# A change to a kernel

A Trainium2 kernel in raw Bass. Each change is traced through the code before it is run; then its result is given, and at the end why.

## The inputs

The reference program's inputs, by name, type and shape:

~~~text
L0_attn_hidden_states: float32 [2, 512, 256]
L0_attn_Wq: float32 [256, 256]
L0_attn_Wk: float32 [256, 64]
L0_attn_Wv: float32 [256, 64]
L0_attn_Wo: float32 [256, 256]
L0_ffn_w_gate_up: float32 [2048, 256]
L0_ffn_w_down: float32 [256, 1024]
L1_attn_W_in: float32 [768, 256]
L1_attn_b_in: float32 [768]
L1_attn_W_out: float32 [256, 256]
L1_attn_b_out: float32 [256]
L1_ffn_router_w: float32 [256, 8]
L1_ffn_gate_w: float32 [8, 256, 512]
L1_ffn_up_w: float32 [8, 256, 512]
L1_ffn_down_w: float32 [8, 512, 256]
~~~

## The kernel

This version passes the check below. Parts that the changes do not touch are left out, as marked.

~~~python
from contextlib import ExitStack
import numpy as np
import concourse.bass as bass
from concourse import mybir
ALU = mybir.AluOpType
ACT = mybir.ActivationFunctionType
F32 = mybir.dt.float32
BF16 = mybir.dt.bfloat16
F32R = mybir.dt.float32r
I32 = mybir.dt.int32
AX = mybir.AxisListType.X
P = 128
B, S, D = 2, 512, 256
TOK = B * S
NT = TOK // P
TB = S // P
KD = D // P
HEADS, KVH, HD = 16, 4, 16
GR = HEADS // KVH
QKH = HEADS + KVH
INTER = 1024
NI = INTER // P
E, EI = 8, 512
KE = EI // P
EW = 2 * KD * EI + KE * D
MT = TOK // P + E - 1
# ... lines 27 to 32 stand in the diff
RW = D + 4
TOKEN_COL, PROB_COL = D, D + 1
XR = TOK // P
# ... lines 36 to 38 left out
QK_AT = 8192 + 2048 + NI * S
WGU_AT = 4096
# ... lines 41 to 44 left out
def const_columns():
    widths = [("ident", P), ("before", P), ("ones", P), ("cos0", TB * 8), ("sin0e", TB * 4), ("sin0o", TB * 4),
# ... lines 47 to 53 left out
def constants():
# ... lines 55 to 65 left out
    put("ident", np.eye(P))
# ... lines 67 to 81 left out
    put("token", p[:, None] + P * np.arange(NT)[None, :])
    return c
def empty_row():
# ... lines 85 to 91 stand in the diff
          "attn_T": .43, "wo": 1.7, "wo_half": 1.7, "rows_T": .43, "logits": 3.4}
    AFTER = .07
    ROWS_MOVED = 3.7
    def __init__(self):
        self.now = {"pe": 0., "act": 0., "dve": 0.}
        self.done = {}
    def needs(self, item):
        kind = item[0]
        if kind == "prob":
            _, n, hh = item
            out = [("exp", GR * n + hh - 2)]
            return out + [("moved", n // TB)] if hh == 0 and n % TB == 0 else out
# ... lines 104 to 107 left out
        if kind in ("gate", "up", "down"):
            bank = {"gate": "bank6", "up": "bank7"}.get(kind, "bank" + str(6 + item[1] % 2))
            return [(bank,)] if item[2] == 0 else []
        if kind == "heads_norm":
            return [("oTs", item[1]), ("misc",)]
        if kind == "max_rows":
            return [("parts", item[1]), ("misc",)]
        if kind in ("stack_T", "attn_T", "wo", "rows_T", "logits"):
# ... lines 116 to 122 left out
    def run(self, item):
        kind = item[0]
        if kind in self.PE:
            self.now["pe"] = self.start(item) + self.PE[kind]
        t = self.now["pe"]
        if kind == "prob":
            self.other("act", .48, ("exp", GR * item[1] + item[2]), t)
        elif kind == "score":
            self.other("dve", .6, ("max", item[1]), t)
        elif kind == "gate" and item[2]:
            self.other("act", .48, ("tanh",), t)
        elif kind == "up":
            self.other("dve", .6, ("bank7",) if item[2] else ("bank6",), t if item[2] else self.done[("tanh",)])
        elif kind == "down" and item[2] == NI - 1:
            self.other("act", .27, ("tanh",), t)
            self.other("dve", .34, ("bank" + str(6 + item[1] % 2),), self.done[("tanh",)])
        elif kind == "heads_out":
            self.other("dve", .6, ("oTs", item[1]), t)
        elif kind == "max_parts":
            self.other("dve", .85, ("parts", item[1]))
        elif kind == "max_rows":
            self.other("act", .48, ("misc",), t)
            self.done[("moved", item[1])] = self.now["act"] + self.ROWS_MOVED
        elif kind in ("heads_norm", "wo"):
            self.other("dve", {"heads_norm": .8, "wo": 1.3}[kind], ("misc",), t)
        elif kind in ("stack_T", "attn_T", "rows_T", "logits"):
            self.other("act", {"stack_T": .9, "logits": .1}.get(kind, .48), ("misc",), t)
        elif kind == "round":
            self.other("act", .48, ("rounded",))
        elif kind == "norm_apply":
            self.other("act", 2., ("norm",))
        elif kind in ("slots", "norm_sums", "norm_root"):
            self.other("dve", {"slots": .55, "norm_sums": 1.2, "norm_root": .7}[kind], (kind,))
def attention_plan():
    fill = []
    for b in range(B):
        for i in range(NI):
            fill += [("gate", b * NI + i, k) for k in range(KD)] + [("up", b * NI + i, k) for k in range(KD)]
        for j in range(TB):
            fill += [("down", b * TB + j, i) for i in range(NI)]
    cost = {"gate": 3, "up": 3, "down": 2}
    total = sum(cost[f[0]] for f in fill)
    spent = 0
    after = {}
# ... lines 167 to 177 left out
    for step, h, stage in ((17, 2, ("attn_T", 0, 0)), (18, 0, ("attn_T", 0, 1)), (18, 2, ("wo", 0, 0)), (19, 1, ("wo", 0, 1)),
# ... lines 179 to 181 left out
                           (21, 2, ("rows_T", 0, 0)), (22, 0, ("rows_T", 0, 1)), (22, 2, ("logits", 0))):
# ... lines 183 to 186 left out
    qkv1 = [("qkv1", j, part) for j in range(TB) for part in range(3)]
    end = [("heads_out", UNITS - 1), qkv1[0], ("heads_norm", UNITS - 1), qkv1[1], ("routing_start",), ("attn_T", last, 1), qkv1[2],
           ("wo", last, 0), ("norm_sums", last, 0), ("wo", last, 1), ("norm_sums", last, 1),
           *[("norm_root", last, stage) for stage in range(4)], ("norm_apply", last), *qkv1[3:],
           ("rows_T", last, 0), ("rows_T", last, 1), ("rope1", 0), ("logits", last)]
    plan = []
    def early(n):
        nonlocal spent
        for _ in range(n):
            f = fill.pop(0)
            spent += cost[f[0]]
            plan.append(f)
    early(2 * KD)
    plan += [("stack_T", 0, c) for c in (8, 0, 1, 9, 2, 3, 4, 5, 6, 7)]
    for m in range(16):
        plan.append(("score", m))
        if m in (7, 11):
            early(1)
    plan += [("max_parts", 0)]
    early(2)
    plan += [("max_rows", 0)]
    early(4)
    start = spent
    clock = Clock()
    def put(item, pace):
        nonlocal spent
        while fill and (spent < pace - SLACK or spent < pace + AHEAD and clock.start(item) > clock.now["pe"] + 0.1
                        and clock.start(fill[0]) < clock.start(item) - 0.1):
            f = fill.pop(0)
            spent += cost[f[0]]
            clock.run(f)
            plan.append(f)
        clock.run(item)
        plan.append(item)
    for n in range(STEPS):
        u, t = divmod(n, TB)
        due_from, due_to = (16 * ((n + 1) // TB + 1) + m for m in SCORES_OF[(n + 1) % TB])
        scores = [("score", m) for m in range(due_from, due_to) if m < 16 * UNITS]
        if n == 0:
            scores = [("score", 16 + m) for m in range(SCORES_OF[1][1])]
        for hh in range(GR):
            pace = start + (total - start) * (GR * n + hh + 1) / (GR * STEPS)
            items = [("prob", n, hh)]
            if hh == 1 and n > 0:
                items.append(("values", n - 1))
            cut = -(-len(scores) // (GR - hh))
            items += scores[:cut]
            scores = scores[cut:]
            if u + 1 < UNITS and (t, hh) == (TB - 1, 0):
                items.append(("max_rows", u + 1))
            if u + 1 < UNITS and (t, hh) == (TB - 2, 2):
                items.append(("max_parts", u + 1))
            for item in items + after.pop((n, hh), []):
                put(item, pace)
    plan += fill
    fill = []
    plan += [("values", STEPS - 1)] + end
    assert not after
    assert not fill
    return plan
def side_work(i):
    return {0: [("norm", 1)], 1: [("sum", 1)], 2: [("branch", 2)], 3: [("branch", 3)]}.get(i, [])
def two_gated_blocks(nc, x_in, wqkv_in, wo_in, wgu_in, wdn_in, win_in, bin_in, wout_in, bout_in,
                     router_in, experts_in, const_in, empty_in, out):
    cols, cwidth = const_columns()
    plan = attention_plan()
# ... lines 253 to 255 left out
    with ExitStack() as ctx:
# ... lines 257 to 260 left out
        def two_views(name, shape, parts):
            with nc.sbuf_tensor(name, shape, F32) as whole:
                pass
            assert sum(words for words, _ in parts) == int(np.prod(shape[1:]))
            return [whole] + [sb(f"{name}_{n}", [P, words], dt) for n, (words, dt) in enumerate(parts)]
# ... lines 266 to 269 left out
        Wm, _, x_high1, _ = two_views("experts", [P, E * EW], [(QK_AT, F32), (KD * S, F32R), (E * EW - QK_AT - KD * S, F32)])
        Sa, _, w_low_words, _ = two_views("shared", [P, 10240], [(WGU_AT, F32), (2 * KD * INTER, F32R), (10240 - WGU_AT - 2 * KD * INTER, F32)])
# ... lines 272 to 280 left out
        tanh_g = sb("tanh_g", [P, 2, 512])
        gated = sb("gated", [P, 2, 512])
# ... lines 283 to 307 left out
        onehot = before_tile(0, -1)
        ident = const("ident")
# ... lines 310 to 318 left out
        hT = in_experts(NI * S).rearrange("p (i s) -> p i s", i=NI)
# ... lines 320 to 331 left out
        wdn = Sa[:, 8192:10240].rearrange("p (i n) -> p i n", i=NI)
# ... lines 333 to 355 left out
        ps = ctx.enter_context(nc.psum_tensor("ps", [P, 8, 512], F32))
        misc = ps[:, 5, :]
        miscb = misc.bitcast(BF16)
        x_in_s = [sem(f"x_loaded{b}") for b in range(B)]
        names = ("acol_psum acol_ready act_step attn_T_ready branch_free branch_psum branch_ready const_loaded "
                 "cos1 counts down_ready down_tanh dve_step e_down e_gate e_gated e_h e_tanh e_up end_free exp_done first_part "
                 "experts_here gate_free gate_ready heads_T heads_copied hmT_ready hm_T identb_ready ksum_sq "
                 "kv_ready kv_summed late_loaded layer1_loaded norm_ready qkv1_copied bias_added w_high_ready w_low_ready x_high_ready x_low_ready logits max_done misc_free mparts_ready mrow_psum  onehot "
                 "out_ready parts_done parts_in pool_step prob_ready product_done product_ready qT_psum qT_ready qk_copied qkv1_psum "
                 "qkv1_ready qkv_psum results_stored rope_q rows_T rows_norm scattered score_ready slots "
                 "slots_copied slots_emptied stack_T stack_copied stack_copied2 std_ready tanh_done tile_experts "
                 "up_free up_ready v_copied values_done vone wdn_loaded wgu_loaded wo_loaded wo_ready "
                 "wqkv_loaded wsc_ready x1_part xnT_psum xnT_ready xsT_ready xs_T y_half y_ready y_tanh ").split()
        s = {n: sem(n) for n in names}
# ... lines 370 to 374 left out
        out_sem = [sem(f"out_stored{q}") for q in range(NT // 2)]
        block = ctx.enter_context(nc.Block())
        def score_at(m):
            u, r = divmod(m, 16)
            return u // KVH, u % KVH, r // TB, r % TB
        bank_use = {}
        uses = {6: 0, 7: 0}
        misc_use = {}
        end_bank = {("attn_T", B - 1, 1): 2, ("wo", B - 1, 0): 0, ("wo", B - 1, 1): 1, ("rows_T", B - 1, 0): 0, ("rows_T", B - 1, 1): 1,
                    ("logits", B - 1): 2}
        end_use = {it: n for n, it in enumerate(end_bank)}
        for it in plan:
            if it in end_bank:
                continue
            if it[0] in ("gate", "up") and it[2] == 0:
                b_ = 6 if it[0] == "gate" else 7
            elif it[0] == "down" and it[2] == 0:
                b_ = 6 + it[1] % 2
            elif it[0] in ("max_rows", "heads_norm", "attn_T", "wo", "rows_T", "logits") or it[:2] == ("stack_T", 1):
                misc_use[it] = len(misc_use)
                continue
            else:
                continue
            bank_use[it[:2]] = (b_, uses[b_])
            uses[b_] += 1
        def place(it):
            if it in end_bank:
                return ps[:, end_bank[it], :], s["end_free"], end_use[it] + 1
            return misc, s["misc_free"], misc_use[it] + 1
        branch_bank = (7, 6, 7, 7)
        q_bank = (0, 1, 2, 5)
        def biased(j):
            return j + 1 if j < 1 else j
        def qkv1_bank(j):
            lo = 6 if j % 2 == 0 else 3
            return ps[:, lo:lo + 2, :]
        free_sem = {6: s["gate_free"], 7: s["up_free"]}
        stack_order = [it[2] for it in plan if it[:2] == ("stack_T", 0)]
        stack_bank = (4, 5, 2, 3)
        def stacked(b, c, n):
            src = ps[0:KS, stack_bank[n % 4] if b == 0 else 5, :].bitcast(BF16)
            dst = qs[0:KS, b, 2 * c:2 * c + 2, :] if c < 8 else ks[0:KS, b, 2 * c - 16:2 * c - 14, :]
# ... lines 417 to 428 left out
        def prepare(b, stage, eng, ops, chain):
# ... lines 430 to 441 left out
            if stage == 0:
# ... lines 443 to 446 left out
                ops.tensor_tensor(ta, rot, angle("cos0", 8, [P, TB, QKH, 8]), ALU.mult)
                ops.tensor_tensor(tbp[:, :, :, :, 0], pair[:, :, :, :, 1], angle("sin0e", 4, shape4), ALU.mult)
                chain(ops.tensor_tensor(tbp[:, :, :, :, 1], pair[:, :, :, :, 0], angle("sin0o", 4, shape4), ALU.mult))
                chain(ops.tensor_tensor(rot, ta, tb, ALU.add))
# ... lines 451 to 484 left out
        def _(sp):
# ... lines 486 to 492 left out
            sp.dma_start(cst[:, early_c:cwidth], const_in[:, early_c:cwidth]).then_inc(s["late_loaded"], 16)
            sp.dma_start(router[:], router_in).then_inc(s["late_loaded"], 16)
            sp.dma_start(xs_dram.rearrange("(i p) d -> p i d", p=P),
                         empty_in.rearrange("p (o d) -> p o d", o=1).to_broadcast([P, MT, RW])).then_inc(s["slots_emptied"], 16)
            for u in range(UNITS):
                b, g = divmod(u, KVH)
                sp.wait_ge(s["misc_free"], misc_use[("max_rows", u)] + 1)
# ... lines 500 to 502 left out
            sp.wait_ge(s["up_ready"], B * NI)
            for dst, src in ((win, win_in), (wout, wout_in), (bin_b, bin_in.partition_broadcast(P)), (bout_b, bout_in.partition_broadcast(P))):
                sp.dma_start(dst, src).then_inc(s["layer1_loaded"], 16)
# ... lines 506 to 511 left out
            for e in range(E):
                if e == late_expert:
                    sp.wait_ge(s["qT_psum"], KD)
                    sp.wait_ge(s["ksum_sq"], 1)
                    sp.wait_ge(s["kv_ready"], 1)
# ... lines 517 to 545 left out
        def _(pool):
# ... lines 547 to 552 left out
            def lower_weights(piece):
                k, lo = weight_pieces[piece]
                pool.wait_ge(s["w_high_ready"], piece + 1)
                w = wgu[:, k, lo:lo + INTER]
                nc.gpsimd.tensor_tensor(w_low(k, lo, lo + INTER), w, w_high(k, lo, lo + INTER).bitcast(F32), ALU.subtract).then_inc(s["w_low_ready"], 1)
            def lower_rows(b):
                for k in range(KD):
                    pool.wait_ge(s["x_high_ready"], KD * b + k + 1)
                    pool.wait_ge(s["qkv_psum"], TB * (b + 1))
                    xk = xnT[:, k, S * b:S * b + S]
                    nc.gpsimd.tensor_tensor(x_low(b, k), xk, x_high(b, k).bitcast(F32), ALU.subtract).then_inc(s["x_low_ready"], 1)
# ... lines 564 to 576 left out
            def key_times_value(b):
                pool.wait_ge(s["rope_q"], b + 1)
                nc.gpsimd.tensor_tensor(kv[:, TB * b:TB * b + TB, :], qkv1[b][:, :, D:2 * D], qkv1[b][:, :, 2 * D:3 * D], ALU.mult
                                        ).then_inc(s["kv_ready"], 1)
            pool.wait_ge(s["qkv1_copied"], 1)
            pool.wait_ge(s["layer1_loaded"], 64)
            nc.gpsimd.tensor_tensor(qkv1[0][:, 1, :], qkv1[0][:, 1, :], bin_b, ALU.add).then_inc(s["bias_added"], 1)
            pool.wait_ge(s["bias_added"], 1)
            key_times_value(0)
            key_norms(0, pool, nc.gpsimd, chain)
            pool.sem_inc(s["norm_ready"], 1)
# ... lines 588 to 614 left out
        def _(act):
# ... lines 616 to 620 left out
            def apply_norm(b):
                act.wait_ge(s["std_ready"], B + b + 1)
                act.wait_ge(s["up_ready"], NI)
# ... lines 624 to 638 left out
            def round_weights(piece):
                k, lo = weight_pieces[piece]
                nc.scalar.activation(w_high(k, lo, lo + INTER), wgu[:, k, lo:lo + INTER], ACT.Copy).then_inc(s["w_high_ready"], 1)
            def round_rows(b, k):
                act.wait_ge(s["xnT_ready"], KD * (b + 1))
                nc.scalar.activation(x_high(b, k), xnT[:, k, S * b:S * b + S], ACT.Copy).then_inc(s["x_high_ready"], 1)
# ... lines 645 to 662 left out
            for it in plan:
                kind = it[0]
                if kind == "qkv1" and it[1:] == (1, 2):
                    act.wait_ge(s["qkv1_psum"], 2)
                    act.wait_ge(s["stack_T"], 10 * B)
                    nc.scalar.activation(qkv1[0][:, 1, :], qkv1_bank(1).rearrange("p a n -> p (a n)")[:, 0:3 * D], ACT.Copy
                                         ).then_inc(s["qkv1_copied"], 1)
# ... lines 670 to 672 left out
                elif kind == "prob":
                    _, n, hh = it
                    act.wait_ge(s["prob_ready"], 4 * n + hh + 1)
                    if n >= 2 and hh == 0:
                        act.wait_ge(s["values_done"], n - 1)
                    nc.scalar.activation(probs[:, n % 2, hh, :], ps[:, 2 + hh % 2, :], ACT.Exp,
                                         scale=float(HD) ** -0.5).then_inc(s["exp_done"], 1)
                elif kind == "stack_T":
                    _, b, c = it
                    n = stack_order.index(c) if b == 0 else 10 + c
                    if b or n % 2 == 0:
                        src, dst = stacked(b, c, n)
                        act.wait_ge(s["stack_T"], n + 1)
                        nc.scalar.activation(dst, src.rearrange("p (h s) -> p h s", h=2), ACT.Copy
                                             ).then_inc(s["misc_free" if b else "stack_copied"], 1)
                elif kind == "norm_apply" and it[1] < B - 1:
                    apply_norm(it[1])
                elif kind == "rows_T":
                    _, b, k = it
                    bank, read, _ = place(it)
                    act.wait_ge(s["rows_T"], KD * b + k + 1)
                    nc.scalar.activation(xnT[:, k, S * b:S * b + S], bank, ACT.Copy).then_inc(read, 1)
                elif kind == "logits":
                    b = it[1]
                    bank, read, _ = place(it)
                    act.wait_ge(s["logits"], b + 1)
                    nc.scalar.activation(small[:, 0, 32 * b:32 * b + 32], bank[:, 0:32], ACT.Exp, scale=-1.0).then_inc(read, 1)
                elif kind == "gate" and it[2] == KD - 1:
                    c = it[1]
                    act.wait_ge(s["gate_ready"], c + 1)
                    if c >= 2:
                        act.wait_ge(s["gate_free"], bank_use[("gate", c - 2)][1] + 1)
                    nc.scalar.activation(tanh_g[:, c % 2, :], ps[:, 6, :], ACT.Tanh, scale=0.5).then_inc(s["tanh_done"], 1)
                elif kind == "down" and it[2] == NI - 1:
                    j = it[1]
                    act.wait_ge(s["down_ready"], j + 1)
                    act.wait_ge(s["up_free"], bank_use[("up", NI * (j // TB) + NI - 1)][1] + 1)
                    if j >= 2:
                        bk, n = bank_use[("down", j - 2)]
                        act.wait_ge(free_sem[bk], n + 1)
                    nc.scalar.activation(gated[:, j % 2, 0:D], ps[:, 6 + j % 2, 0:D], ACT.Tanh, scale=0.25).then_inc(s["down_tanh"], 1)
                elif kind == "max_rows":
                    u = it[1]
                    act.wait_ge(s["mrow_psum"], u + 1)
                    if u >= 2:
                        act.wait_ge(row_sem[u % 2], 48 * (u // 2))
                    nc.scalar.activation(mrow[0:SPLIT * GR, u % 2, :], miscb[0:SPLIT * GR, 0:S], ACT.Copy).then_inc(s["misc_free"], 1)
                elif kind == "attn_T":
# ... lines 721 to 724 left out
                    bank, read, _ = place(it)
                    nc.scalar.activation(anT[:, it[2], :], bank, ACT.Copy).then_inc(read, 1)
# ... lines 727 to 740 left out
            def result_tanh(k):
# ... lines 742 to 744 left out
                nc.scalar.activation(ytanh, ysb[:, k % 2, :], ACT.Tanh).then_inc(s["y_tanh"], 1)
            def tile(i):
# ... lines 747 to 749 left out
                nc.scalar.activation(tanh_g[:, i % 2, :], ps[:, i % 2, :], ACT.Tanh, scale=0.5).then_inc(s["e_tanh"], 1)
# ... lines 751 to 769 left out
        def _(dve):
# ... lines 771 to 802 left out
            nc.vector.tensor_copy(identb[:], ident).then_inc(s["identb_ready"], 1)
# ... lines 804 to 812 left out
            def rope1(b):
# ... lines 814 to 825 left out
                dve.wait_ge(s["bias_added"], 1)
                nc.vector.tensor_tensor(ta, rot, angle("cos1", [P, TB, 2, ROT]), ALU.mult)
                nc.vector.tensor_tensor(tbp[:, :, :, :, 0], pair[:, :, :, :, 1], angle("sin1e", half), ALU.mult)
                chain(nc.vector.tensor_tensor(tbp[:, :, :, :, 1], pair[:, :, :, :, 0], angle("sin1o", half), ALU.mult))
                nc.vector.tensor_tensor(rot, ta, tb, ALU.add).then_inc(s["rope_q"], 1)
# ... lines 831 to 833 left out
            for it in plan:
                kind = it[0]
                if kind == "score":
                    m = it[1]
                    b, g, hh, t = score_at(m)
                    dve.wait_ge(s["score_ready"], m + 1)
                    if m % 16 == 0 and m:
                        dve.wait_ge(s["mparts_ready"], m // 16)
                    nc.vector.tensor_reduce(nmax[:, 4 * t + hh:4 * t + hh + 1], ps[:, m % 2, :], AX, ALU.max,
                                            negate=True).then_inc(s["max_done"], 1)
# ... lines 844 to 853 left out
                elif kind == "norm_sums":
                    _, b, c = it
# ... lines 856 to 861 left out
                elif kind == "max_parts":
                    u = it[1]
                    dve.wait_ge(s["max_done"], 16 * (u + 1))
                    if u:
                        dve.wait_ge(s["mrow_psum"], u)
                    v = nmax[:].rearrange("p (t h) -> p t h", t=TB)
                    r0 = nres[:, 0, :].rearrange("p (t h) -> p t h", t=TB)
                    chain(nc.vector.tensor_copy(mparts[:, :, 0, :], v))
                    chain(nc.vector.tensor_tensor(r0, v, mparts[:, :, 0, :], ALU.subtract))
                    chain(nc.vector.tensor_copy(mparts[:, :, 1, :], r0))
                    nc.vector.tensor_tensor(mparts[:, :, 2, :], r0, mparts[:, :, 1, :], ALU.subtract).then_inc(s["mparts_ready"], 1)
                elif kind == "up" and it[2] == 0:
                    c = it[1]
                    b, i = divmod(c, NI)
                    dve.wait_ge(s["tanh_done"], c + 1)
                    if i < 2 and b:
                        dve.wait_ge(s["down_tanh"], TB * b)
                    nc.vector.scalar_tensor_tensor(gated[:, c % 2, :], tanh_g[:, c % 2, :], 1.0, ps[:, 6, :], ALU.add, ALU.mult
                                                   ).then_inc(s["gate_free"], 1)
                elif kind == "up" and it[2] == KD - 1:
                    c = it[1]
                    b, i = divmod(c, NI)
                    dve.wait_ge(s["gate_free"], bank_use[("gate", c)][1] + 1)
                    dve.wait_ge(s["up_ready"], c + 1)
                    if b and i == 0:
                        dve.wait_ge(s["down_ready"], TB * b)
                    nc.vector.tensor_tensor(hT[:, i, :], gated[:, c % 2, :], ps[:, 7, :], ALU.mult).then_inc(s["up_free"], 1)
                    dve.wait_ge(s["up_free"], bank_use[("up", c)][1] + 1)
                elif kind == "down" and it[2] == NI - 1:
                    j = it[1]
                    dve.wait_ge(s["down_tanh"], j + 1)
                    if j == 0:
                        dve.wait_ge(s["parts_done"], B)
                    bk, n = bank_use[("down", j)]
                    nc.vector.scalar_tensor_tensor(gx[:, j, :], gated[:, j % 2, 0:D], 1.0, ps[:, bk, 0:D], ALU.add, ALU.mult
                                                   ).then_inc(free_sem[bk], 1)
# ... lines 898 to 903 left out
                elif kind == "heads_norm":
# ... lines 905 to 912 left out
                    nc.vector.tensor_tensor(an[:, :, 64 * g:64 * g + 64].rearrange("p t (h c) -> p t h c", h=GR),
                                            o4[:, :, :, 0:HD], r.to_broadcast([P, TB, GR, HD]), ALU.mult).then_inc(s["misc_free"], 1)
                elif kind == "wo":
                    _, b, c = it
# ... lines 917 to 919 left out
                    for a in (0, 1):
                        bk, k_ = bank_use[("down", j + a)]
                        dve.wait_ge(free_sem[bk], k_ + 1)
                    t = gx[:, j:j + 2, :].rearrange("p j n -> p (j n)")
                    xx = x[:, j:j + 2, :].rearrange("p j n -> p (j n)")
                    bank, read, value = place(it)
                    nc.vector.tensor_tensor(t, t, bank, ALU.mult).then_inc(read, 1)
                    dve.wait_ge(read, value)
                    nc.vector.scalar_tensor_tensor(xx, t, 0.25, xx, ALU.mult, ALU.add).then_inc(s["x1_part"], 1)
# ... lines 929 to 932 left out
                elif kind == "routing_start":
                    dve.wait_ge(s["late_loaded"], 32)
# ... lines 935 to 944 left out
            dve.wait_ge(*place(("logits", B - 1))[1:])
# ... lines 946 to 955 left out
            nc.vector.tensor_tensor(before_tile(3), before_tile(2), before_tile(2, 4), ALU.add).then_inc(s["onehot"], 1)
# ... lines 957 to 986 left out
            def sum_tiles(b):
                dve.wait_ge(s["kv_ready"], b + 1)
# ... lines 989 to 994 left out
                ins.then_inc(s["kv_summed"], 1)
# ... lines 996 to 1001 left out
            def branch(c):
                two = lambda a: a[:, 2 * c:2 * c + 2, 0:D]
                bank = ps[:, branch_bank[c], :].rearrange("p (j n) -> p j n", j=2)
# ... lines 1005 to 1008 left out
                nc.vector.tensor_tensor(two(gx), two(gx), two(xn), ALU.add).then_inc(s["branch_ready"], 1)
            qkv1_bias(TB + 1)
            qkv1_bias(TB + 2)
            dve.wait_ge(s["norm_ready"], 1)
# ... lines 1013 to 1018 left out
            def result(k):
# ... lines 1020 to 1024 left out
                nc.vector.scalar_tensor_tensor(ysb[:, k % 2, :], ytanh, 1.0, ysb[:, k % 2, :], ALU.add, ALU.mult).then_inc(s["y_ready"], 1)
            def tile(i):
# ... lines 1027 to 1029 left out
                nc.vector.scalar_tensor_tensor(gated[:, i % 2, :], tanh_g[:, i % 2, :], 1.0, ps[:, i % 2, :], ALU.add, ALU.mult
# ... lines 1031 to 1033 left out
                nc.vector.tensor_tensor(hm[:, i % 2, :], gated[:, i % 2, :], ps[:, 2 + i % 2, :], ALU.mult).then_inc(s["e_h"], 1)
# ... lines 1035 to 1048 left out
            def total(q):
# ... lines 1050 to 1053 left out
                nc.vector.tensor_tensor(x[:, 2 * q:2 * q + 2, :], ya[:, 2 * q:2 * q + 2, :], x[:, 2 * q:2 * q + 2, :], ALU.add
                                        ).then_inc(s["out_ready"], 1)
            for q in range(NT // 2):
                if q < NT // 2 - 1:
                    dve.wait_ge(result_sem[q], 16)
                    nc.vector.tensor_tensor(ya[:, 2 * q:2 * q + 2, :], yg[:, 2 * q:2 * q + 2, :], gx[:, 2 * q:2 * q + 2, :], ALU.mult
                                            ).then_inc(s["product_done"], 1)
                if q:
                    total(q - 1)
# ... lines 1063 to 1071 stand in the diff
                    for k in range(KD):
                        last = nc.tensor.transpose(ps[:, KD * b + k, P * t:P * t + P], xn[:, TB * b + t, P * k:P * k + P], ident)
                        if t == TB - 1:
# ... lines 1075 to 1088 left out
            def misc_bank(it):
                if misc_use.get(it):
                    pe.wait_ge(s["misc_free"], misc_use[it])
            def wo_product(b, c, a, k, bank):
                at_ = P * (2 * c + a)
                return nc.tensor.matmul(bank[:, D * a:D * a + D], anT[:, k, at_:at_ + P], wo[:, k, :],
                                        start=k == 0 and a == 0, stop=k == KD - 1 and a == 1)
            def qkv(j, part):
                bank = qkv1_bank(j)
                if part:
                    pass
                elif j == 0:
                    pe.wait_ge(s["layer1_loaded"], 64)
                    for bk in (6, 7):
                        pe.wait_ge(free_sem[bk], uses[bk])
# ... lines 1104 to 1106 left out
                elif j == 3:
                    pe.wait_ge(s["qkv1_copied"], 1)
                else:
                    pe.wait_ge(s["qkv1_ready"], biased(j - 2))
                for lo, hi, a, k in (((0, 512, 0, 0),), ((0, 512, 0, 1),), ((512, 768, 1, 0), (512, 768, 1, 1)))[part]:
                    last = nc.tensor.matmul(bank[:, a, 0:hi - lo], xnT[:, k, P * j:P * j + P], win[:, k, lo:hi],
# ... lines 1113 to 1115 left out
            for it in plan:
                kind = it[0]
                if kind == "stack_T":
                    _, b, c = it
# ... lines 1120 to 1130 left out
                    src, _ = stacked(b, c, n)
# ... lines 1132 to 1136 left out
                elif kind == "rows_T":
                    _, b, k = it
                    bank = place(it)[0]
                    pe.wait_ge(s["rows_norm"], NT + TB * (b + 1))
                    misc_bank(it)
                    for t in range(TB):
                        last = nc.tensor.transpose(bank[:, P * t:P * t + P], xn[:, TB * b + t, P * k:P * k + P], ident)
                    last.then_inc(s["rows_T"], 1)
                elif kind == "logits":
                    b = it[1]
                    if b == 0:
                        pe.wait_ge(s["late_loaded"], 32)
                    bank = place(it)[0]
                    if bank is misc:
                        pe.wait_ge(*place(("rows_T", b, KD - 1))[1:])
                    for k in range(KD):
                        pe.wait_ge(*place(("rows_T", b, k))[1:])
                        for t in range(TB):
                            j = TB * b + t
                            last = nc.tensor.matmul(bank[:, E * t:E * t + E], xnT[:, k, P * j:P * j + P], router[:, k, :],
                                                    start=k == 0 and t == 0, stop=k == KD - 1 and t == TB - 1)
                    last.then_inc(s["logits"], 1)
                elif kind == "score":
                    m = it[1]
                    b, g, hh, t = score_at(m)
# ... lines 1162 to 1165 left out
                    if m == 16 * KVH:
                        pe.wait_ge(s["misc_free"], misc_use[("stack_T", 1, 9)] + 1)
                    if m >= 2:
                        pe.wait_ge(s["max_done"], m - 1)
                    nc.tensor.matmul(ps[:, m % 2, :], qs[0:KS, b, GR * g + hh, P * t:P * t + P], ks[0:KS, b, g, :],
                                     start=True, stop=True).then_inc(s["score_ready"], 1)
                elif kind == "max_rows":
                    u = it[1]
                    pe.wait_ge(s["mparts_ready"], u + 1)
# ... lines 1175 to 1177 left out
                                                   mparts[:, t, :, :].rearrange("p a h -> p (a h)"), identb[:])
                    last.then_inc(s["mrow_psum"], 1)
                elif kind == "prob":
                    _, n, hh = it
                    u, t = divmod(n, TB)
                    b, g = divmod(u, KVH)
                    if t == 0 and hh == 0:
                        pe.wait_ge(row_sem[u % 2], 48 * (u // 2 + 1))
                    q = GR * n + hh
                    if q >= 2:
                        pe.wait_ge(s["exp_done"], q - 1)
                    nc.tensor.matmul(ps[:, 2 + hh % 2, :], ks[0:KM, b, g, P * t:P * t + P], qs[0:KM, b, GR * g + hh, :],
                                     start=True, stop=True).then_inc(s["prob_ready"], 1)
                elif kind == "values":
# ... lines 1192 to 1197 left out
                    for hh in range(GR):
                        last = nc.tensor.matmul(ps[VW * hh:VW * hh + VW, 4, :], vaug[:, TB * b + t, g, :], probs[:, n % 2, hh, :],
                                                start=t == 0, stop=t == TB - 1)
                    last.then_inc(s["values_done"], 1)
                elif kind == "heads_norm":
# ... lines 1203 to 1205 left out
                    for t in range(TB):
                        last = nc.tensor.transpose(misc[:, P * t:P * t + P], oTs[:, P * t:P * t + P], ident)
                    last.then_inc(s["heads_T"], 1)
                elif kind == "attn_T":
                    _, b, k = it
                    bank = place(it)[0]
                    g = (KVH // KD) * (k + 1) - 1 if b == B - 1 else KVH - 1
                    pe.wait_ge(s["misc_free"], misc_use[("heads_norm", KVH * b + g)] + 1)
                    misc_bank(it)
                    for t in range(TB):
                        last = nc.tensor.transpose(bank[:, P * t:P * t + P], an[:, t, P * k:P * k + P], ident)
                    last.then_inc(s["attn_T_ready"], 1)
                elif kind == "wo_half":
                    b = it[1]
                    pe.wait_ge(*place(("attn_T", b, 0))[1:])
                    pe.wait_ge(s["max_done"], 16 * UNITS)
# ... lines 1222 to 1224 left out
                elif kind == "wo":
                    _, b, c = it
# ... lines 1227 to 1235 left out
                elif kind in ("gate", "up"):
                    _, c, k = it
                    b, i = divmod(c, NI)
                    bk, n = bank_use[(kind, c)]
                    if k == 0 and n:
                        pe.wait_ge(free_sem[bk], n)
                    half = int(kind == "up")
                    if c == 0:
                        pe.wait_ge(s["w_low_ready"], weight_pieces.index((k, INTER * half)) + 1)
                    if i == 0:
                        pe.wait_ge(s["x_low_ready"], KD * b + k + 1)
# ... lines 1247 to 1249 left out
                    for n_, (w_, x_) in enumerate(((0, 0), (0, 1), (1, 0))):
                        ins = nc.tensor.matmul(ps[:, bk, :], w_parts[w_], x_parts[x_], start=k == 0 and n_ == 0, stop=k == KD - 1 and n_ == 2)
                    if k == KD - 1:
                        ins.then_inc(s[kind + "_ready"], 1)
                elif kind == "down":
                    _, j, i = it
                    bk, n = bank_use[("down", j)]
                    if i == 0:
                        pe.wait_ge(free_sem[bk], n)
                        if j == 0:
                            pe.wait_ge(s["wdn_loaded"], 16)
                    if j % TB == 0:
                        pe.wait_ge(s["up_free"], bank_use[("up", NI * (j // TB) + i)][1] + 1)
                    ins = nc.tensor.matmul(ps[:, bk, 0:D], hT[:, i, P * (j % TB):P * (j % TB) + P], wdn[:, i, :],
                                           start=i == 0, stop=i == NI - 1)
                    if i == NI - 1:
                        ins.then_inc(s["down_ready"], 1)
            def whole_qkv(j):
# ... lines 1268 to 1277 stand in the diff
                if i:
                    pe.wait_ge(s["xsT_ready"], i)
                for k in range(KD):
                    last = nc.tensor.transpose(ps[:, 4, P * k:P * k + P], slot_row(i, P * k, P * k + P), ident)
                last.then_inc(s["xs_T"], 1)
            def hidden_T(i):
# ... lines 1284 to 1286 left out
                for k in range(KE):
                    last = nc.tensor.transpose(ps[:, 5, P * k:P * k + P], hm[:, i % 2, P * k:P * k + P], ident)
# ... lines 1289 to 1323 left out
            def q_T(n):
# ... lines 1325 to 1328 left out
                for t in range(TB):
                    last = nc.tensor.transpose(ps[:, q_bank[n], P * t:P * t + P], qkv1[b][:, t, P * k:P * k + P], ident)
                last.then_inc(s["qT_psum"], 1)
            def token_sum(b):
                if b:
                    pe.wait_ge(s["branch_free"], 1)
                pe.wait_ge(s["kv_summed"], b + 1)
# ... lines 1336 to 1352 left out
            whole_qkv(TB + 3)
# ... lines 1354 to 1356 left out
            branch(1)
            q_T(2)
            q_T(3)
# ... lines 1360 to 1366 stand in the diff
                for kind, n in side_work(i):
                    if kind == "sum":
                        token_sum(n)
# ... lines 1370 to 1407 left out
~~~

## The check

Each version is built for the chip and then run in the instruction-level simulator with its race detector on. The run must end, and the outputs must be finite and agree with the reference within bounds. A version can fail by a data race, a semaphore race, a deadlock, NaN or inf, wrong values, a read of memory that it has not written, or a refusal by the build. The simulator fills memory that was never written with NaN and refuses most reads of bytes that still belong to an earlier tile.

## Change 1, to the kernel above

~~~diff
--- before.py
+++ after.py
@@ -27,6 +27,7 @@
 SLOTS = MT * P
 SPLIT = 3
 WARM_UP = 14
+ROWS_WARM, TILE_WARM, SUM_WARM = 14, 10, 0
 NSTACK = 6
 KS = NSTACK * HD
 KM = KS + SPLIT
@@ -85,7 +86,7 @@
     r = np.zeros((P, RW), np.float32)
     r.view(np.int32)[:, TOKEN_COL] = TOK
     return r
-SCORES_OF = ((0, 4), (4, 9), (9, 13), (13, 16))
+SCORES_OF = ((0, 4), (4, 8), (8, 12), (12, 16))
 SLACK, AHEAD = 5, 16
 class Clock:
     PE = {"prob": .22, "score": .22, "values": .9, "stack_T": .45, "gate": .65, "up": .65, "down": .43, "heads_norm": .43, "max_rows": .22,
@@ -1063,9 +1064,11 @@
             total(NT // 2 - 1)
         @block.tensor
         def _(pe):
+            def keep_warm(n, bank):
+                for _ in range(n):
+                    nc.tensor.transpose(ps[:, bank, 0:P], ident, ident)
             pe.wait_ge(s["const_loaded"], 16)
-            for _ in range(WARM_UP):
-                nc.tensor.transpose(ps[:, 7, 0:P], ident, ident)
+            keep_warm(WARM_UP, 7)
             for b in range(B):
                 for t in range(TB):
                     pe.wait_ge(s["rows_norm"], TB * b + t + 1)
@@ -1268,10 +1271,10 @@
                 for part in range(3):
                     qkv(j, part)
             whole_qkv(TB)
+            whole_qkv(TB + 1)
             pe.wait_ge(s["onehot"], 1)
             nc.tensor.matmul(ps[:, 5, 0:NT * E + E], const("before"), onehot, start=True, stop=False)
             nc.tensor.matmul(ps[:, 5, 0:NT * E + E], const("ones"), before_tile(3), start=False, stop=True).then_inc(s["counts"], 1)
-            whole_qkv(TB + 1)
             whole_qkv(TB + 2)
             def rows_T(i):
                 pe.wait_ge(x_sem[i % XR], 16 * (i // XR + 1))
@@ -1360,7 +1363,9 @@
             pe.wait_ge(s["qkv1_ready"], biased(NT - 1))
             pe.wait_ge(s["qT_ready"], B * KD)
             pe.wait_ge(s["slots"], 1)
+            keep_warm(ROWS_WARM, 3)
             rows_T(0)
+            keep_warm(TILE_WARM, 3)
             pe.wait_ge(s["tile_experts"], 1)
             for i in range(SURE):
                 tile(i)
~~~

### Trace

1. The diff, hunk by hunk.
   - Three constants are added: ROWS_WARM 14, TILE_WARM 10, SUM_WARM 0.
   - `SCORES_OF` changes from (0,4),(4,9),(9,13),(13,16) to four equal groups of 4. It reorders `score` items in `plan`, which touches banks 0 and 1, `nmax`, `score_ready`, `max_done` and `mparts_ready`.
   - The warm-up loop becomes `keep_warm(n, bank)`. The first call is still 14 transposes into bank 7.
   - `whole_qkv(TB + 1)` moves ahead of the `onehot` wait and the two count matmuls in bank 5.
   - 14 transposes into bank 3 go before `rows_T(0)`, and 10 after it, before the `tile_experts` wait.

2. The first warm-up. `keep_warm(WARM_UP, 7)` emits the same instruction and count after the same `const_loaded` wait. Nothing differs.

3. `SCORES_OF`, coverage. Are all scores still issued once? The prologue issues m = 0..15. At n=0, `scores = [("score", 16 + m) for m in range(SCORES_OF[1][1])]` gives 16..23. At n=1, index 2 gives 24..27. At n=2, index 3 gives 28..31. At n=3, (n+1)//TB = 1 gives 32..35. The order is contiguous and ascending, so bank parity m % 2 and `pe.wait_ge(s["max_done"], m - 1)` remain consistent.

4. `SCORES_OF`, position within a step. Where does score 31 fall against `max_parts`? The split is `cut = -(-len(scores) // (GR - hh))`. At n=2 there are four scores: hh=0 takes ceil(4/4)=1 (28), hh=1 takes ceil(3/3)=1 (29), hh=2 takes ceil(2/2)=1 (30), and hh=3 takes 31. The condition `(t, hh) == (TB - 2, 2)` is (2, 2), so `("max_parts", 1)` is appended at hh=2, right after score 30 and before score 31. `put` may insert gate, up or down fill, but it never swaps the listed items.

5. The old table for comparison. At n=2 it had 29, 30, 31. The cuts were ceil(3/4)=1, ceil(2/3)=1, ceil(1/2)=1, so score 31 landed at hh=2, before `max_parts` in `items`. Under that table the last score preceded it.

6. What the vector queue does with the new order. It walks the same `plan`. For `max_parts` with u=1 it executes `dve.wait_ge(s["max_done"], 16 * (u + 1))`, which is 32. The printed increment of `max_done` is the `tensor_reduce` in the `score` branch, one per score, on this same queue. By this point scores 0..30 have passed, giving 31. The 32nd increment belongs to score 31's reduce, which stands behind the wait in program order. The Trainium skill describes the VectorE queue as strict FIFO, so that reduce cannot pass the wait. The semaphore stays at 31.

7. Could the tensor queue supply anything? It can issue score 31, since m - 1 = 30 is met, but that raises only `score_ready`. Its later `max_rows` for unit 1 waits `mparts_ready` 2, which comes from the blocked `max_parts`. The row DMAs for unit 1 wait on `misc_free` after that `max_rows`, and prob n=4 waits on `row_sem`. Everything downstream stops. The first `max_parts` (u=0) is unaffected, because the prologue emits it after all 16 scores and its wait is 16.

8. The planner's own clock. Could it reject the order when the kernel is built? `needs` for `max_parts`, and the body of `start`, are left out. No printed line raises on this order; the asserts cover only `after` and `fill`.

9. The moved `whole_qkv(TB + 1)`. j=5 uses banks 3 and 4, and waits `qkv1_ready` at biased(3) = 3, the drain of j=3. The j=3 items and `rope1` of batch 0 are in `end`, inside the plan, before the one-hot work; the bias lines themselves are left out. The counts use bank 5, disjoint from 3 and 4. `whole_qkv(TB + 2)` keeps its place after the counts. No cycle shows here.

10. `keep_warm(…, 3)`. Does someone still read bank 3? The last printed user is qkv j=7 in banks 3 and 4, and `pe.wait_ge(s["qkv1_ready"], biased(NT - 1))` waits for 7 just above, which closes it. Tile 1 later writes bank 3 from the tensor queue, and the Trainium skill says matmuls complete in program order. `ident` is also the operand of `rows_T`, so it is live. The bank of `token_sum` is not printed and stays open.

11. Weighing. The self-wait in step 6 is certain on every schedule and comes early, in step n=2 of attention, long before the moved projection and the bank-3 transposes. The forecast is a deadlock: the vector queue waits for `max_done` 32 while only its own later instruction could raise it from 31.

Verdict before the run: it deadlocks (chance of passing: 3 in 100).

### Result

The version deadlocked.

~~~text
DeadlockException: Deadlock detected!
simulate(): machine quiescent with 8 timeline(s) still parked — deadlock:
  Core 0: DVE waits for an instruction of its own.
  The program has branches, so an instruction said to be still to come may never run.
  Core 0: DVE is stuck at I-1434 (EventSemaphore, just before kernel.py:870): max_done (Sem145) is 31 and must be >= 32. DVE I-1447 (TensorReduce, kernel.py:843) would add 1, but comes 8 instructions after this wait, on the same engine; 96 more instructions would add to it.
  Core 0: PE is stuck at I-2699 (EventSemaphore, just before kernel.py:1180): mparts_ready (Sem147) is 1 and must be >= 2. DVE I-1441 (TensorTensor, kernel.py:873) would add 1, but comes 4 instructions after I-1434, where DVE is stuck; 6 more instructions would add to it.
  Core 0: ACT is stuck at I-536 (Activation, kernel.py:720): mrow_psum (Sem148) is 1 and must be >= 2. PE I-2703 (Matmult, kernel.py:1180) would add 1, but comes 4 instructions after I-2699, where PE is stuck; 6 more instructions would add to it.
  Core 0: PL is stuck at I-257 (EventSemaphore, just before kernel.py:564): x_high_ready (Sem142) is 2 and must be >= 3. ACT I-606 (Activation, kernel.py:645) would add 1, but comes 40 instructions after I-536, where ACT is stuck; 1 more instruction would add to it.
  Core 0: SP is stuck at I-67 (DMACopy, kernel.py:502): misc_free (Sem146) is 3 and must be >= 4. ACT I-536 (Activation, kernel.py:720) would add 1, but ACT is stuck at it; 30 more instructio
~~~

## Trying a fix

Steps 4 and 6 found this: DVE is stuck with max_done at 31, needing 32, before its own I-1447, score 31's reduce. Placing `max_parts` at hh 3 follows that score in each of the seven later units and keeps the even `SCORES_OF`.

~~~diff
--- before.py
+++ after.py
@@ -236,5 +236,5 @@
             if u + 1 < UNITS and (t, hh) == (TB - 1, 0):
                 items.append(("max_rows", u + 1))
-            if u + 1 < UNITS and (t, hh) == (TB - 2, 2):
+            if u + 1 < UNITS and (t, hh) == (TB - 2, GR - 1):
                 items.append(("max_parts", u + 1))
             for item in items + after.pop((n, hh), []):
~~~

Score 31 now precedes `max_parts` 1, whose wait can reach 32. `max_rows` 1 still follows at n=3, hh=0, and score 32 follows `max_parts` and waits for `mparts_ready` 2, so `nmax` is safe. The main risk is `wo_half`, whose step is left out: at n=26, hh=2 it would wait for `max_done` 128 before score 127. Clock-driven fill may shift, and the moved projection and bank-3 transposes are still untested. A pass is likely. Chance of passing: 84 in 100.

The patched version passed the check.

The run confirms that `max_parts` after the fourth cut clears the wait, and that `wo_half` does not block; that risk was a guess at left-out lines. The patched version was not run on a chip. It cures the order and keeps the whole change, with no added wait, but leaves fewer listed items between `max_parts` and `max_rows`. Step 5's table would mend it too, at the cost of the even split.

## Why change 1 failed

The deciding rule: an engine that runs its queue in order cannot satisfy a wait with an increment that only a later instruction of the same queue makes. The order comes from the one `plan` that the vector queue walks, and the Trainium skill states that VectorE's queue is strict FIFO.

Before the change, the last group held three scores, so the cuts ended at hh=2, ahead of `max_parts` in `items`. No wait or assert guarded that order; only the table's sizes did.

A chip would be expected to hang too, since an in-order queue cannot reach the later reduce; not run.

The trace in hindsight. The forecast was right, and by the reported cause. Steps 4 and 6 decided it, and the chain in step 7 agrees with the message. The recount of steps 3 to 5 holds.

Step 8 left open the hidden parts of `needs` and `start`; the first result settles that they did not reject the order, since the program reached the simulator. Step 9 leaned on left-out bias lines, and step 10 left the bank of `token_sum` open. The first run stopped before either. The patched version keeps the moved projection and the bank 3 transposes and passed the check, so neither brought a deadlock, a reported race or wrong values there. The bank of `token_sum` itself is still not printed, and no hunk was tested alone.

To carry over. When a table that spreads work over steps is rebalanced, recompute where the last item of each group lands relative to any consumer placed at a fixed step. If producer and consumer share one in-order queue, the last producer must come before the wait that counts it.
